# A change to a kernel

A Trainium2 kernel in raw Bass. Each change is traced through the code before it is run; then its result is given, and at the end why.

## The inputs

The reference program's inputs, by name, type and shape:

~~~text
x: float32 [2, 1024, 256]
ctx_512: float32 [2, 77, 128]
g_xattn: float32 [2]
g_ffn: float32 [2]
L0_xattn_Wq: float32 [256, 256]
L0_xattn_bq: float32 [256]
L0_xattn_Wk: float32 [128, 256]
L0_xattn_bk: float32 [256]
L0_xattn_Wv: float32 [128, 256]
L0_xattn_bv: float32 [256]
L0_ffn_w1: float32 [256, 1024]
L0_ffn_b1: float32 [1024]
L0_ffn_w2: float32 [1024, 256]
L0_ffn_b2: float32 [256]
L1_xattn_Wq: float32 [256, 256]
L1_xattn_bq: float32 [256]
L1_xattn_Wk: float32 [128, 256]
L1_xattn_bk: float32 [256]
L1_xattn_Wv: float32 [128, 256]
L1_xattn_bv: float32 [256]
L1_xattn_Wo: float32 [256, 256]
L1_xattn_bo: float32 [256]
L1_ffn_wg: float32 [256, 8]
L1_ffn_w1: float32 [8, 256, 1024]
L1_ffn_b1: float32 [8, 1024]
L1_ffn_w2: float32 [8, 1024, 256]
L1_ffn_b2: float32 [8, 256]
~~~

## The kernel

This version passes the check below. Parts that the changes do not touch are left out, as marked.

~~~python
from contextlib import ExitStack
import concourse.bass as bass
from concourse import mybir
F32 = mybir.dt.float32
F32R = mybir.dt.float32r
BF16 = mybir.dt.bfloat16
I32 = mybir.dt.int32
U32 = mybir.dt.uint32
ALU = mybir.AluOpType
ACT = mybir.ActivationFunctionType
AX_X = mybir.AxisListType.X
P = 128
GRID8 = 1.5 * 2.0 ** 15
GRID0 = 1.5 * 2.0 ** 23
STEP = 0.25
STEP_UNITS = 64
LN_EPS = 1e-5
GATE_EPS = 1e-9
ORDER = [0, 1, 2, 3, 5, 6, 7, 8, 4, 9]
ROUNDS = ([(0, c) for c in range(4)] + [(1, c) for c in range(4)]
          + [(2, 0), (2, 1), (2, 2), (3, 0), (2, 3), (3, 1), (3, 2), (3, 3), (3, 4)])
PIECES = [(0, 4), (4, 4), (8, 4), (12, 3), (15, 1)]
LAG = 3
def bcast(ap, shape):
    return ap.to_broadcast(shape)
def flamingo_gated_two_layers(nc, x, ctx_512, g_xattn, g_ffn,
                              Wq0, bq0, Wk0, bk0, Wv0, bv0, w1_0, b1_0, w2_0, b2_0,
                              Wq1, bq1, Wk1, bk1, Wv1, bv1, Wo1, bo1, wg, w1, b1, w2, b2, out):
    B, S, D = x.shape
    KEYS, CD = ctx_512.shape[1:]
    FF = w1_0.shape[1]
    NE = wg.shape[1]
    TOK = B * S
    NT = TOK // P
    NC = NT // 4
    KD = D // P
    PAIRS = FF // (2 * P)
    HEADS, HD = 16, D // 16
    HH = HEADS // KD
    HK = HH * KEYS
    KJ = -(-HK // P)
    CAP = 2 * TOK // NE
    SLOT_TILES = NE * CAP // P
    KP = KEYS + 1
    NB_PAIRS = NC * PAIRS
    RING = 2 * PAIRS
# ... lines 47 to 50 left out
    normed_rows = nc.dram_tensor("normed_rows", [TOK, D], F32).ap()
    normed_tiles = normed_rows.rearrange("(t p) d -> p t d", p=P)
    with ExitStack() as ctx:
        def sb(name, shape, dt=F32):
            return ctx.enter_context(nc.sbuf_tensor(name, shape, dt))
        def sem(name):
            return ctx.enter_context(nc.semaphore(name))
# ... lines 58 to 66 left out
        tmp = sb("tmp", [P, 8192])
# ... lines 68 to 77 left out
        NBR = 8 + 8 * NE + 8
# ... lines 79 to 92 left out
        slot_gate = sb("slot_gate", [P, SLOT_TILES])
        src_idx = sb("src_idx", [P, SLOT_TILES], I32)
        dst_idx = sb("dst_idx", [P, SLOT_TILES], I32)
        PS = ctx.enter_context(nc.psum_tensor("PS", [P, 8, 512], F32))
        B1_0, B1, BK0, BQ0, BQ1, BK1 = 0, 8, 8 + 8 * NE, 10 + 8 * NE, 12 + 8 * NE, 14 + 8 * NE
        def view(a, *shape):
            n = 1
            for s in shape:
                n *= s
            v = tmp[:, a:a + n]
            names = " ".join(f"d{i}" for i in range(len(shape)))
            if len(shape) == 1:
                return v
            return v.rearrange(f"p ({names}) -> p {names}", **{f"d{i}": s for i, s in enumerate(shape)})
        at = [0]
        def take(*shape):
            n = 1
            for s in shape:
                n *= s
            v = view(at[0], *shape)
            at[0] += n
            return v
# ... lines 115 to 154 left out
        r_at = [3744]
        def small_take(*shape):
            n = 1
            for d in shape:
                n *= d
            v = view(r_at[0], *shape)
            r_at[0] += n
            return v
        logits = small_take(NT, NE)
        top = small_take(NT, NE)
        topi = small_take(NT, NE)
        elog = small_take(NT, NE)
        gval = small_take(2, NT)
        ixf = small_take(2, NT)
        scr_idx = small_take(2, 32)
        notfirst = small_take(NE, 2 * NT)
        posk = small_take(32)
        al = small_take(32)
        bl = small_take(16).bitcast(BF16)
        iota_e = small_take(NE)
        iota_a = small_take(32)
        iota_b = small_take(P // 2).bitcast(BF16)
        part1 = small_take(1)
        tile_no = small_take(NT)
        sume = small_take(NT)
        mask_bf = small_take(NE * NT).bitcast(BF16).rearrange("p (e k t) -> p e k t", e=NE, k=2)
        assert r_at[0] <= 5024
        r_at[0] = 0
        maskf = small_take(NE, 2, NT)
        incl = small_take(NE, 2, NT)
        posall = small_take(NE, 2, NT)
        gleft = small_take(2, NT)
        gate_bf = small_take(3 * NT).bitcast(BF16).rearrange("p (a k t) -> p a k t", a=3, k=2)
        onehotB = view(5120, 2048).bitcast(BF16).rearrange("p (q n) -> p q n", q=32)
        sel_tok = view(7168, 1024).bitcast(BF16).rearrange("p (q a n) -> p q a n", q=32, a=2)
        sel_gate = view(2048, 1536).bitcast(BF16).rearrange("p (q a n) -> p q a n", q=32, a=3)
        onehotA = view(1024, 32, 32)
        b2e_bc = kv[:, 0:NE * D].rearrange("p (e d) -> p e d", e=NE)
        gD = view(0, 2, 2, 512)
        yD = view(2048, 2, 4, D)
        tD = view(4096, 4, D)
        T = PS[:, 0:2, :]
        H = PS[:, 2:6, :].rearrange("p (s f) n -> p s f n", s=2)
        O = PS[:, 6:8, :].rearrange("p b (t d) -> p (b t) d", d=D)
        ST = PS[0:KP, 2, :]
        SA = PS[:, 3, 0:4 * KEYS].rearrange("p (t n) -> p t n", t=4)
        ATA = PS[:, 2, :]
        SC = PS[:, 2:5, :]
        AT0, AT1, PV = PS[:, 5, :], PS[:, 6, :], PS[:, 7, 0:2 * (P + HH)]
        LG = PS[:, 1, 0:4 * NE].rearrange("p (t e) -> p t e", t=4)
        def score_pieces():
            return [(0, 0, 6 * KEYS, 0, 0), (0, 6 * KEYS, HK, 1, 0),
                    (1, 0, 4 * KEYS, 1, 2 * KEYS), (1, 4 * KEYS, HK, 2, 0)]
# ... lines 208 to 214 left out
        dve_chain = sem("dve_chain")
# ... lines 216 to 238 left out
        x1_ready = sem("x1_ready")
        hid_ready = sem("hid_ready")
        pre_ready = sem("pre_ready")
        knot_ready = sem("knot_ready")
        gelu_ready = sem("gelu_ready")
        slope_ready = sem("slope_ready")
        slope_used = sem("slope_used")
        shift_ready = sem("shift_ready")
        quant_ready = sem("quant_ready")
        hhi_ready = sem("hhi_ready")
        hlo_ready = sem("hlo_ready")
        hT_used = sem("hT_used")
        val_psum = sem("val_psum")
        val_copied = sem("val_copied")
        o_free = sem("o_free")
        x2_ready = sem("x2_ready")
        q_ready = sem("q_ready")
        q_copied = sem("q_copied")
        c_scores = sem("c_scores")
        c_shift = sem("c_shift")
        c_exp = sem("c_exp")
        c_trA = sem("c_trA")
        c_trB = sem("c_trB")
        c_copA = sem("c_copA")
        c_copB = sem("c_copB")
# ... lines 264 to 276 left out
        rt_exp = sem("rt_exp")
        rt_rank = sem("rt_rank")
        rt_tile = sem("rt_tile")
        rt_sel = sem("rt_sel")
        rt_hot = sem("rt_hot")
        rt_slots = sem("rt_slots")
        idx_ready = sem("idx_ready")
        b2e_loaded = sem("b2e_loaded")
        rt_consts = sem("rt_consts")
        gates_read = sem("gates_read")
        gathered = [[sem(f"gathered{s}_{j}") for j in range(4)] for s in range(2)]
        e_gelu = sem("e_gelu")
        y_ready = sem("y_ready")
        added = sem("added")
        def round_of(stage, c):
            return ROUNDS.index((stage, c))
        NR = len(ROUNDS)
        def tiles_of(r):
            if r >= NR:
                return 0, 4
            stage, c = ROUNDS[r]
            return PIECES[c] if stage == 3 else (4 * c, 4)
        def saves_before(r):
            return sum(1 for q in range(r % 2, r, 2) if ROUNDS[q][0] == 3)
        def x_ready(eng, stage, c):
            if stage == 0:
                eng.wait_ge(x_loaded[c], 16)
            elif stage == 1:
                eng.wait_ge(x1_ready, 4 * (c + 1))
            elif stage == 2:
                eng.wait_ge(x2_ready, c + 1)
            else:
                eng.wait_ge(x3_ready, PIECES[c][0] + PIECES[c][1])
        def round_used(eng, r):
            s, c = ROUNDS[r] if r < NR else (4, 0)
            if s == 0:
                eng.wait_ge(a_columns, c + 1)
            elif s == 1:
                eng.wait_ge(hid_ready, PAIRS * (c + 1))
            elif s == 2:
                eng.wait_ge(q_ready, c + 1)
            elif s == 3:
                eng.wait_ge(lgT_ready, c + 1)
            else:
                eng.wait_ge(hid_ready, NB_PAIRS + PAIRS * (r - NR + 1))
        block = ctx.enter_context(nc.Block())
        N_FIRST, N_LATER = 9, 9
        @block.sync
        def _(sp):
            def first(dst, src):
                sp.dma_start(dst, src).then_inc(first_loaded, 16)
            def later(dst, src):
                sp.dma_start(dst, src).then_inc(setup_loaded, 16)
            def load_x(c):
                sp.dma_start(xr[:, 4 * c:4 * c + 4, :], xf[:, 4 * c:4 * c + 4, :]).then_inc(x_loaded[c], 16)
# ... lines 332 to 367 left out
            def save(d):
                r = round_of(3, d)
                i, n = tiles_of(r)
                sp.wait_ge(x3_ready, i + n)
                sp.dma_start(out_tiles[:, i:i + n, :], xr[:, i:i + n, :]).then_inc(out_init, 16)
                sp.wait_ge(xn_ready, r + 1)
                sp.dma_start(normed_tiles[:, i:i + n, :], xn[:, r % 2, 0:n, :]).then_inc(xn_saved[r % 2], 16)
# ... lines 375 to 390 left out
        def _(pool):
            def link(ins, n=[0]):
                n[0] += 1
                ins.then_inc(pool_chain, 1)
                pool.wait_ge(pool_chain, n[0])
            pool.memset(minus_half[:, :], -0.5).then_inc(consts_made, 1)
            link(pool.memset(ident[:, :], 0.0))
            pool.affine_select(out=ident[:, :], in_=ident[:, :], compare_op=ALU.not_equal, fill=1.0,
                               base=0, pattern=[[-1, P]], channel_multiplier=1).then_inc(consts_made, 1)
            link(pool.memset(headmask, 1.0))
            link(pool.affine_select(out=headmask, in_=headmask, compare_op=ALU.is_ge, fill=0.0,
                                    base=0, pattern=[[-HD, HH]], channel_multiplier=1))
            pool.affine_select(out=headmask, in_=headmask, compare_op=ALU.is_ge, fill=0.0,
                               base=HD - 1, pattern=[[HD, HH]], channel_multiplier=-1).then_inc(consts_made, 1)
            link(pool.memset(rowmask, 1.0))
            link(pool.affine_select(out=rowmask, in_=rowmask, compare_op=ALU.is_ge, fill=0.0,
                                    base=0, pattern=[[P, KJ], [-KEYS, HH]], channel_multiplier=1))
            pool.affine_select(out=rowmask, in_=rowmask, compare_op=ALU.is_ge, fill=0.0,
                               base=KEYS - 1, pattern=[[-P, KJ], [KEYS, HH]],
                               channel_multiplier=-1).then_inc(consts_made, 1)
            pool.memset(ones_bf[:, :], 1.0).then_inc(consts_made, 1)
            link(pool.memset(tri[:, :], 0.0))
            pool.affine_select(out=tri[:, :], in_=tri[:, :], compare_op=ALU.is_ge, fill=-1.0,
                               base=-1, pattern=[[1, P]], channel_multiplier=-1).then_inc(consts_made, 1)
            pool.wait_ge(consts_made, 6)
            def power(r):
                pool.wait_ge(var_ready, r + 1)
                n = tiles_of(r)[1]
                pool.tensor_tensor(rstd[:, r % 2, 0:n], ve[:, r % 2, 0:n], minus_half[:, 0:n],
                                   ALU.pow).then_inc(rstd_ready, 1)
            def low_parts(u):
                pool.wait_ge(w_hi_ready, u + 1)
                pool.tensor_tensor(w_lo[:, u % RING, :, :, :].rearrange("p a b c -> p (a b c)"),
                                   w_raw[:, u % 2, :, :, :].rearrange("p a b c -> p (a b c)"),
                                   w_hi[:, u % RING, :, :, :].rearrange("p a b c -> p (a b c)").bitcast(F32),
                                   ALU.subtract).then_inc(w_lo_ready, 1)
# ... lines 427 to 429 left out
            for m in range(KD):
                for b in range(2):
                    pool.tensor_tensor(Kblk[:, m, b, :].rearrange("p (h k) -> p h k", h=HH),
                                       bcast(KT1[:, m, b, :].unsqueeze(1), [P, HH, KEYS]),
                                       bcast(headmask.unsqueeze(2), [P, HH, KEYS]), ALU.mult).then_inc(keys_placed, 1)
            for c in range(NC):
                low_parts(c)
                if c + 3 <= NC:
                    power(c + 3)
            for g in range(NB_PAIRS + 1):
# ... lines 440 to 443 left out
                    pool.tensor_tensor(kB[:, g % 2, :, :], kB[:, g % 2, :, :], g0B[:, g % 2, :, :],
                                       ALU.subtract).then_inc(slope_ready, 1)
                if g >= 1:
                    k = g - 1
                    pool.wait_ge(hhi_ready, k + 1)
                    if k >= 4:
                        pool.wait_ge(hT_used, k - 3)
                    pool.tensor_tensor(hT_lo[:, k % 4, :, :], hB[:, k % 2, :, :],
                                       hT_hi[:, k % 4, :, :].bitcast(F32), ALU.subtract).then_inc(hlo_ready, 1)
            pool.wait_ge(hT_used, NB_PAIRS)
            flag = dict(allow_small_or_imprecise_dtypes=True)
            pool.iota(iota_e, pattern=[[1, NE]], base=0, channel_multiplier=0, **flag).then_inc(rt_consts, 1)
            pool.iota(iota_a, pattern=[[1, 32]], base=0, channel_multiplier=0, **flag).then_inc(rt_consts, 1)
            pool.iota(iota_b, pattern=[[1, P]], base=0, channel_multiplier=0, **flag).then_inc(rt_consts, 1)
            pool.iota(part1, pattern=[[1, 1]], base=1, channel_multiplier=1, **flag).then_inc(rt_consts, 1)
            pool.iota(tile_no, pattern=[[1, NT]], base=0, channel_multiplier=0, **flag).then_inc(rt_consts, 1)
            link(pool.memset(notfirst, 1.0))
            pool.memset(notfirst[:, :, 0:1], 0.0).then_inc(rt_consts, 1)
            for c in range(NC):
                if c + 1 < NC:
                    power(round_of(2, c + 1))
                low_parts(PAIRS + 2 * c)
                if c >= 1:
                    power(round_of(3, c - 1))
                low_parts(PAIRS + 2 * c + 1)
            for d in range(NC - 1, len(PIECES)):
                power(round_of(3, d))
            pool.wait_ge(rt_consts, 6)
            pool.wait_ge(rt_tile, 1)
            for k in range(2):
                ins = pool.tensor_tensor(sel_tok[:, 16 * k:16 * k + 16, 1, :], onehotA[:, 16 * k:16 * k + 16, :],
                                         bcast(tile_no.unsqueeze(2), [P, NT, 32]), ALU.mult)
            ins.then_inc(rt_sel, 1)
            def gather(e):
                if e == 0:
                    pool.wait_ge(idx_ready, 1)
                    for r in (NR, NR + 1):
                        pool.wait_ge(xn_saved[r % 2], 16 * saves_before(r))
                pool.wait_ge(tr_ready, NR + e - 1)
                for j in range(4):
                    a = 4 * e + j
                    pool.indirect_dma_start(xn[:, (NR + e) % 2, j, :], None, normed_rows,
                                            bass.IndirectOffsetOnAxis(ap=src_idx[:, a:a + 1].bitcast(U32), axis=0),
                                            bounds_check=TOK - 1, oob_is_err=False).then_inc(gathered[e % 2][j], 16)
            def scatter(e):
                pool.wait_ge(y_ready, e + 1)
                if e == 0:
                    pool.wait_ge(out_init, 16 * len(PIECES))
                else:
                    pool.wait_ge(added, 64 * e)
                for j in range(4):
                    a = 4 * e + j
                    pool.indirect_dma_start(out_rows,
                                            bass.IndirectOffsetOnAxis(ap=dst_idx[:, a:a + 1].bitcast(U32), axis=0),
                                            yD[:, e % 2, j, :], None, bounds_check=TOK - 1, oob_is_err=False,
                                            compute_op=ALU.add).then_inc(added, 16)
            gather(0)
            gather(1)
            for e in range(NE):
                if e + 2 < NE:
                    gather(e + 2)
                scatter(e)
            pool.wait_ge(added, 64 * NE)
        @block.scalar
        def _(act):
            def link(ins, n=[0]):
                n[0] += 1
                ins.then_inc(act_chain, 1)
                act.wait_ge(act_chain, n[0])
            def x_hi(r):
                act.wait_ge(tr_ready, r + 1)
                if r >= 2:
                    round_used(act, r - 2)
                n = P * tiles_of(r)[1]
                act.activation(xT_hi[:, r % 2, :, 0:n], T[:, :, 0:n], ACT.Copy).then_inc(xhi_ready, 1)
            def high_parts(u):
                act.wait_ge(raw_loaded[u % 2], 32 * (u // 2 + 1))
                if u >= RING:
                    v = u - RING
                    last = NB_PAIRS if v < PAIRS else NB_PAIRS + v - PAIRS + 1
                    act.wait_ge(hT_used, last)
                if u == RING - 1:
                    act.wait_ge(a_scores, NC)
                act.activation(w_hi[:, u % RING, :, :, :].rearrange("p a b c -> p (a b c)"),
                               w_raw[:, u % 2, :, :, :].rearrange("p a b c -> p (a b c)"),
                               ACT.Copy).then_inc(w_hi_ready, 1)
# ... lines 530 to 549 left out
            def add_bias(g):
                act.wait_ge(hid_ready, g + 1)
                if g == 0:
                    act.wait_ge(late_split, 1)
                    act.wait_ge(keys_placed, 4)
                    act.wait_ge(val_copied, KJ)
                if g >= 2:
                    act.wait_ge(slope_used, g - 1)
                for f in range(2):
                    col = B1_0 + 2 * (g % PAIRS) + f
                    act.activation(kB[:, g % 2, f, :], H[:, g % 2, f, :], ACT.Identity,
                                   bias=biasT[:, col:col + 1]).then_inc(pre_ready, 1)
            def apply(r):
                act.wait_ge(shift_ready, r - NC)
                act.wait_ge(tr_ready, r - 1)
                c = r - NC - 1
                if c >= 2:
                    act.wait_ge(x2_ready, c - 1)
                for i in range(4):
                    ins = act.activation(xn[:, r % 2, i, :], xr[:, 4 * ROUNDS[r][1] + i, :], ACT.Identity,
                                         scale=rstd[:, r % 2, i:i + 1], bias=neg_mean[:, r % 2, i:i + 1])
                ins.then_inc(xn_ready, 1)
            add_bias(0)
            for g in range(NB_PAIRS + 1):
# ... lines 574 to 584 left out
                if g >= 1:
                    k = g - 1
                    act.wait_ge(quant_ready, k + 1)
                    if k >= 4:
                        act.wait_ge(hT_used, k - 3)
                    act.activation(hT_hi[:, k % 4, :, :], hB[:, k % 2, :, :], ACT.Copy).then_inc(hhi_ready, 1)
                if g < NB_PAIRS:
# ... lines 592 to 595 left out
            def copy_queries(c):
                act.wait_ge(q_ready, c + 1)
                for m in range(KD):
                    act.activation(qT[:, m, :], T[:, m, :], ACT.Identity,
                                   bias=biasT[:, BQ1 + m:BQ1 + m + 1]).then_inc(q_copied, 1)
            def copy_logits(c):
                act.wait_ge(lgT_ready, c + 1)
                if c >= 1:
                    act.wait_ge(lg_ready, c)
                n = P * PIECES[c][1]
                act.activation(lgT[0:NE, 0:n], T[0:NE, 0, 0:n], ACT.Copy).then_inc(lgT_copied, 1)
# ... lines 607 to 647 left out
            act.activation(elog, elog, ACT.Exp).then_inc(rt_exp, 1)
            act.wait_ge(rt_consts, 6)
            act.wait_ge(rt_tile, 1)
            act.activation(sel_tok[:, :, 0, :], onehotA, ACT.Copy, scale=part1).then_inc(rt_sel, 1)
# ... lines 652 to 667 left out
        def _(dve):
            marks = [0]
            def mark(ins):
                marks[0] += 1
                ins.then_inc(dve_chain, 1)
                return marks[0]
            def link(ins):
                dve.wait_ge(dve_chain, mark(ins))
            def stats(r):
                stage, c = ROUNDS[r]
# ... lines 678 to 689 left out
            def apply(r):
                dve.wait_ge(rstd_ready, r + 1)
                if r >= 2:
                    dve.wait_ge(tr_ready, r - 1)
                if saves_before(r):
                    dve.wait_ge(xn_saved[r % 2], 16 * saves_before(r))
                first, n = tiles_of(r)
                for i in range(n):
                    ins = dve.tensor_scalar(xn[:, r % 2, i, :], xr[:, first + i, :],
                                            mv[:, r % 2, i, 0:1], rstd[:, r % 2, i:i + 1],
                                            ALU.subtract, ALU.mult)
                ins.then_inc(xn_ready, 1)
            def x_lo(r):
                dve.wait_ge(xhi_ready, r + 1)
                n = P * tiles_of(r)[1]
                dve.tensor_tensor(xT_lo[:, r % 2, :, 0:n], T[:, :, 0:n], xT_hi[:, r % 2, :, 0:n].bitcast(F32),
                                  ALU.subtract).then_inc(xlo_ready, 1)
# ... lines 707 to 729 left out
            def rest_of_setup():
                dve.tensor_copy(ctx_rep, bcast(ctxT.unsqueeze(2), [P, 2, HH, KEYS]))
                dve.wait_ge(setup_loaded, 16 * N_LATER)
                dve.wait_ge(setup_psum, 4)
                dve.tensor_tensor(V0[0:KEYS, :, :], PS[0:KEYS, 7, :].rearrange("p (b d) -> p b d", b=2),
                                  bcast(bv0_bc[0:KEYS, :].unsqueeze(1), [KEYS, 2, D]), ALU.add)
                for m in range(KD):
                    ins = dve.tensor_scalar(KT1[:, m, :, :], PS[:, 5, m * 2 * KEYS:(m + 1) * 2 * KEYS]
                                            .rearrange("p (b k) -> p b k", b=2),
                                            biasT[:, BK1 + m:BK1 + m + 1], None, ALU.add)
                ins.then_inc(setup_sbuf, 1)
# ... lines 741 to 753 left out
            for c in range(NC):
# ... lines 755 to 767 left out
                for i in range(4):
                    t = 4 * c + i
                    dve.scalar_tensor_tensor(out=xr[:, t, :], in0=O[:, i, :], scalar=recA[:, i:i + 1],
                                             in1=xr[:, t, :], op0=ALU.mult, op1=ALU.add).then_inc(x1_ready, 1)
                if c + 2 <= NC:
                    apply(c + 2)
# ... lines 774 to 781 left out
            def segment(g):
                a, k = aB[:, g % 2, :, :], kB[:, g % 2, :, :]
                dve.wait_ge(pre_ready, 2 * (g + 1))
                if g >= 2:
                    dve.wait_ge(quant_ready, g - 1)
                link(dve.tensor_scalar(a, k, GRID8, None, ALU.add))
                dve.tensor_scalar(k.bitcast(I32), a.bitcast(I32), -STEP_UNITS, None,
                                  ALU.bitwise_and).then_inc(knot_ready, 1)
                dve.wait_ge(knot_ready, g + 1)
                offset_at[g % 2] = mark(dve.tensor_scalar(a.bitcast(I32), a.bitcast(I32), STEP_UNITS - 1, None,
                                                          ALU.bitwise_and))
            offset_at = [0, 0]
            def interpolate(g):
                a = aB[:, g % 2, :, :]
                dve.wait_ge(dve_chain, offset_at[g % 2])
                dve.wait_ge(slope_ready, g + 1)
                dve.tensor_tensor(a, a.bitcast(I32), kB[:, g % 2, :, :], ALU.mult).then_inc(slope_used, 1)
                dve.wait_ge(slope_used, g + 1)
                link(dve.scalar_tensor_tensor(out=a, in0=a, scalar=1.0 / STEP_UNITS, in1=g0B[:, g % 2, :, :],
                                              op0=ALU.mult, op1=ALU.add))
                if g >= 2:
                    dve.wait_ge(hhi_ready, g - 1)
                    dve.wait_ge(hlo_ready, g - 1)
                dve.tensor_scalar(hB[:, g % 2, :, :], a, GRID8, -GRID8, ALU.add, ALU.add).then_inc(quant_ready, 1)
            def center(r):
                dve.wait_ge(rstd_ready, r + 1)
                dve.scalar_tensor_tensor(out=neg_mean[:, r % 2, :], in0=mv[:, r % 2, :, 0], scalar=-1.0,
                                         in1=rstd[:, r % 2, :], op0=ALU.mult,
                                         op1=ALU.mult).then_inc(shift_ready, 1)
            def ffn_residual(c):
                dve.wait_ge(hT_used, PAIRS * (c + 1))
                yb = xn[:, (c + 1) % 2, :, :]
                dve.wait_ge(tr_ready, NC + c + 2)
                dve.tensor_tensor(yb, O, bcast(b2_bc[:, :].unsqueeze(1), [P, 4, D]), ALU.add).then_inc(o_free, 1)
                dve.wait_ge(o_free, c + 1)
                link(dve.tensor_scalar(yb, yb, GRID8, -GRID8, ALU.add, ALU.add))
                dve.scalar_tensor_tensor(out=xr[:, 4 * c:4 * c + 4, :], in0=yb, scalar=tg[:, 2:3],
                                         in1=xr[:, 4 * c:4 * c + 4, :], op0=ALU.mult,
                                         op1=ALU.add).then_inc(x2_ready, 1)
# ... lines 821 to 853 left out
            def normalise(s):
                dve.wait_ge(c_pv, s + 1)
                pv = PV.rearrange("p (m n) -> p m n", m=2)
                rc = recC[:, s % 2, :].rearrange("p (m h) -> p m h", m=2)
                if s >= 2:
                    dve.wait_ge(c_ctr, s - 1)
                link(dve.reciprocal(rc, pv[:, :, P:P + HH]))
                dve.tensor_tensor(conc[:, s % 2, :].rearrange("p (m h d) -> p m h d", m=2, h=HH),
                                  pv[:, :, 0:P].rearrange("p m (h d) -> p m h d", h=HH),
                                  bcast(rc.unsqueeze(3), [P, 2, HH, HD]), ALU.mult).then_inc(c_conc, 1)
            def heads_residual(s):
                dve.wait_ge(c_wo, s + 1)
                y = yC[:, s % 2, :]
                dve.tensor_tensor(y, AT1[:, 256:512], bo_bc[:, :], ALU.add).then_inc(c_wofree, 1)
                dve.wait_ge(c_wofree, s + 1)
                dve.scalar_tensor_tensor(out=xr[:, s, :], in0=y, scalar=tg[:, 1:2], in1=xr[:, s, :],
                                         op0=ALU.mult, op1=ALU.add).then_inc(x3_ready, 1)
            def take_logits(c):
                dve.wait_ge(lg_ready, c + 1)
                first, n = PIECES[c]
                dve.tensor_copy(logits[:, first:first + n, :], LG[:, 0:n, :]).then_inc(lg_copied, 1)
            def top_two(c):
# ... lines 876 to 885 left out
                if c == 0:
                    dve.wait_ge(rt_consts, 6)
                for k in range(2):
                    ins = dve.tensor_tensor(mask_bf[:, :, k, here].rearrange("p e t -> p t e"),
# ... lines 890 to 892 left out
            for t in range(NT + 2):
# ... lines 894 to 913 left out
                if t == NT:
                    stats(round_of(3, 3))
                if t % 4 == 1 and c >= 2:
                    take_logits(c - 2)
                if t % 4 == 1 and 1 <= c < NC:
                    stats(round_of(3, c - 1))
                if t % 4 == 2 and c >= 2:
                    link(top_two(c - 2))
            r3, r4 = round_of(3, 3), round_of(3, 4)
# ... lines 923 to 929 left out
            take_logits(4)
            top_two(4).then_inc(rt_rank, 1)
            dve.tensor_tensor(elog, logits, bcast(top[:, :, 0:1], [P, NT, NE]), ALU.subtract).then_inc(rt_in, 1)
            dve.wait_ge(rt_rank, 2)
            tile_count = PS[:, 5, 256:512]
            link(dve.tensor_tensor_scan(incl.rearrange("p e k t -> p (e k t)"),
                                        notfirst.rearrange("p e s -> p (e s)"), tile_count, 0.0,
                                        ALU.mult, ALU.add))
            link(dve.tensor_tensor(posall.rearrange("p e k t -> p (e k t)"),
                                   incl.rearrange("p e k t -> p (e k t)"), PS[:, 5, 0:256], ALU.add))
            link(dve.tensor_tensor(maskf, posall, mask_bf[:, :, :, :], ALU.mult))
            link(dve.tensor_reduce(posk, maskf.rearrange("p e k t -> p (k t) e"), AX_X, ALU.add))
            link(dve.tensor_scalar(al, posk, 1.0 / P, -(0.5 - 0.5 / P), ALU.mult, ALU.add))
            link(dve.tensor_scalar(al, al, GRID0, -GRID0, ALU.add, ALU.add))
            link(dve.scalar_tensor_tensor(out=bl, in0=al, scalar=-float(P), in1=posk, op0=ALU.mult, op1=ALU.add))
            ixf2 = ixf.rearrange("p k t -> p (k t)")
            link(dve.scalar_tensor_tensor(out=al, in0=ixf2, scalar=float(CAP // P), in1=al,
                                          op0=ALU.mult, op1=ALU.add))
            link(dve.tensor_scalar(posk, posk, float(CAP), 1000.0, ALU.is_ge, ALU.mult))
            link(dve.tensor_tensor(al, al, posk, ALU.add))
            def rows_hot(part):
                q = 8 * part
                dve.tensor_tensor(onehotB[:, q:q + 8, :], bcast(bl[:, q:q + 8].unsqueeze(2), [P, 8, P]),
                                  bcast(iota_b.unsqueeze(1), [P, 8, P]), ALU.is_equal).then_inc(rt_hot, 1)
            dve.tensor_tensor(onehotA, bcast(al.unsqueeze(2), [P, 32, 32]),
                              bcast(iota_a.unsqueeze(1), [P, 32, 32]), ALU.is_equal).then_inc(rt_tile, 1)
            for q in range(4):
                rows_hot(q)
            dve.wait_ge(rt_exp, 1)
            link(dve.tensor_reduce(sume, elog, AX_X, ALU.add))
            link(dve.reciprocal(sume, sume))
            link(dve.tensor_tensor(elog, elog, bcast(sume.unsqueeze(2), [P, NT, NE]), ALU.mult))
            dve.wait_ge(rt_slots, 1)
            link(dve.tensor_copy(posk, PS[:, 4, 0:32]))
            link(dve.scalar_tensor_tensor(out=posk, in0=PS[:, 4, 32:64], scalar=float(P), in1=posk,
                                          op0=ALU.mult, op1=ALU.add))
            link(dve.tensor_scalar(scr_idx[:, 0, :], posk, 1.0, -1.0, ALU.max, ALU.add))
            dve.tensor_copy(src_idx[:, :], scr_idx[:, 0, :]).then_inc(idx_ready, 1)
            link(dve.tensor_scalar(scr_idx[:, 1, :], posk, 0.0, 2.0 * TOK, ALU.is_equal, ALU.mult))
            dve.tensor_tensor(dst_idx[:, :], scr_idx[:, 0, :], scr_idx[:, 1, :], ALU.add).then_inc(idx_ready, 1)
            for k in range(2):
                m = mask_bf[:, :, k, :].rearrange("p e t -> p t e")
                link(dve.tensor_tensor(maskf.rearrange("p e k t -> p k t e")[:, k, :, :], elog, m, ALU.mult))
                link(dve.tensor_reduce(gval[:, k, :], maskf.rearrange("p e k t -> p k t e")[:, k, :, :],
                                       AX_X, ALU.add))
# ... lines 975 to 984 left out
            for a in range(3):
                ins = dve.tensor_tensor(sel_gate[:, :, a, :], onehotA,
                                        bcast(gate_bf[:, a, :, :].rearrange("p k t -> p (k t)").unsqueeze(2),
                                              [P, 32, 32]), ALU.mult)
            ins.then_inc(rt_hot, 1)
            x_lo(NR)
            def split_hidden(G):
                k = NB_PAIRS + G
                dve.wait_ge(e_gelu, 2 * (G + 1))
                dve.wait_ge(hT_used, k - 3)
                dve.tensor_copy(hT_hi[:, k % 4, :, :], gD[:, G % 2, :, :]).then_inc(hhi_ready, 1)
                dve.wait_ge(hhi_ready, k + 1)
                dve.tensor_tensor(hT_lo[:, k % 4, :, :], gD[:, G % 2, :, :],
                                  hT_hi[:, k % 4, :, :].bitcast(F32), ALU.subtract).then_inc(hlo_ready, 1)
            def low_parts(u):
                dve.wait_ge(w_hi_ready, u + 1)
                dve.tensor_tensor(w_lo[:, u % RING, :, :, :].rearrange("p a b c -> p (a b c)"),
                                  w_raw[:, u % 2, :, :, :].rearrange("p a b c -> p (a b c)"),
                                  w_hi[:, u % RING, :, :, :].rearrange("p a b c -> p (a b c)").bitcast(F32),
                                  ALU.subtract).then_inc(w_lo_ready, 1)
            def expert_out(e):
                if e == 0:
                    dve.wait_ge(b2e_loaded, 16)
                dve.wait_ge(hT_used, NB_PAIRS + PAIRS * (e + 1))
                dve.tensor_tensor(tD, O, bcast(b2e_bc[:, e, :].unsqueeze(1), [P, 4, D]),
                                  ALU.add).then_inc(o_free, 1)
                dve.wait_ge(o_free, NC + e + 1)
                if e >= 2:
                    dve.wait_ge(added, 64 * (e - 1))
                for j in range(4):
                    ins = dve.tensor_scalar(yD[:, e % 2, j, :], tD[:, j, :],
                                            slot_gate[:, 4 * e + j:4 * e + j + 1], None, ALU.mult)
                ins.then_inc(y_ready, 1)
                dve.wait_ge(y_ready, e + 1)
            for G in range(NE * PAIRS + LAG):
                if G < NE * PAIRS:
                    if G % PAIRS == 3 and G // PAIRS + 1 < NE:
                        x_lo(NR + G // PAIRS + 1)
                    split_hidden(G)
                    if G == 1:
                        dve.wait_ge(rt_slots, 2)
                        link(dve.tensor_copy(slot_gate[:, :], T[:, 0, 64:96]))
                        link(dve.tensor_tensor(slot_gate[:, :], slot_gate[:, :], T[:, 0, 32:64], ALU.add))
                        dve.tensor_tensor(slot_gate[:, :], slot_gate[:, :], T[:, 0, 0:32], ALU.add).then_inc(gates_read, 1)
                    u = 3 * PAIRS + G - LAG - 1
                    if 3 * PAIRS <= u < (NE + 1) * PAIRS:
                        low_parts(u)
                if G >= LAG and (G - LAG) % PAIRS == PAIRS - 1:
                    expert_out((G - LAG) // PAIRS)
        @block.tensor
        def _(pe):
            def split_mm(o, lhs, rhs, start, stop, skip=False):
                (lh, ll), (rh, rl) = lhs, rhs
                pe.matmul(o, lh, rh, start=start, stop=False, skip_group_check=skip)
                pe.matmul(o, lh, rl, start=False, stop=False, skip_group_check=skip)
                return pe.matmul(o, ll, rh, start=False, stop=stop, skip_group_check=skip)
            def transpose_x(r):
                if r < NR:
                    pe.wait_ge(xn_ready, r + 1)
                T_free()
                turned[0] += 1
                for i in range(tiles_of(r)[1]):
                    if r >= NR:
                        e = r - NR
                        pe.wait_ge(gathered[e % 2][i], 16 * (e // 2 + 1))
                    for k in range(KD):
                        ins = pe.transpose(T[:, k, P * i:P * i + P], xn[:, r % 2, i, P * k:P * k + P], ident[:, :])
                ins.then_inc(tr_ready, 1)
            def xT(r, k, a=0, n=512):
                return xT_hi[:, r % 2, k, a:a + n], xT_lo[:, r % 2, k, a:a + n]
            turned, queries, logit_chunks, logit_rows = [0], [0], [0], [0]
            def T_free():
                if turned[0]:
                    pe.wait_ge(xlo_ready, turned[0])
                if queries[0]:
                    pe.wait_ge(q_copied, KD * queries[0])
                if logit_chunks[0]:
                    pe.wait_ge(lgT_copied, logit_chunks[0])
                if logit_rows[0]:
                    pe.wait_ge(lg_copied, logit_rows[0])
# ... lines 1065 to 1075 left out
            def keys(bank, w):
                for m in range(KD):
                    ins = pe.matmul(PS[:, bank, m * 2 * KEYS:(m + 1) * 2 * KEYS], w[:, P * m:P * m + P],
                                    ctxT.rearrange("p b k -> p (b k)"), start=True, stop=True)
                return ins
# ... lines 1081 to 1092 left out
            def values(j):
                n = min(P, HK - j * P)
                if j >= 2:
                    pe.wait_ge(val_copied, j - 1)
                for b in range(2):
                    rows = ctx_rep[:, b, :, :].rearrange("p h k -> p (h k)")[:, P * j:P * j + n]
                    ins = pe.matmul(PS[0:n, 4 + j % 2, D * b:D * b + D], rows, wv1_sb, start=True, stop=True)
                ins.then_inc(val_psum, 1)
# ... lines 1101 to 1137 left out
            def unit_of(g):
                return g % PAIRS if g < NB_PAIRS else g - NB_PAIRS + PAIRS
            def hidden(g):
                r = NC + g // PAIRS if g < NB_PAIRS else NR + (g - NB_PAIRS) // PAIRS
                u = unit_of(g)
                pe.wait_ge(xlo_ready, r + 1)
                pe.wait_ge(w_lo_ready, u + 1)
                if 2 <= g < NB_PAIRS:
                    pe.wait_ge(pre_ready, 2 * (g - 1))
                elif g == 0:
                    pe.wait_ge(a_trcopied, NC)
                elif g == 1:
                    pe.wait_ge(val_copied, KJ)
                elif g >= NB_PAIRS + 2:
                    pe.wait_ge(e_gelu, 2 * (g - NB_PAIRS - 1))
                for f in range(2):
                    for k in range(KD):
                        w = [a[:, u % RING, 0, k, P * f:P * f + P] for a in (w_hi, w_lo)]
                        ins = split_mm(H[:, g % 2, f, :], w, xT(r, k), k == 0, k == KD - 1)
                ins.then_inc(hid_ready, 1)
            def project(g):
                u = unit_of(g)
                n, p = divmod(g, PAIRS)
                pe.wait_ge(hlo_ready, g + 1)
                if p == 0 and n > 0:
                    pe.wait_ge(o_free, n)
                elif p == 0:
                    pe.wait_ge(x1_ready, NT)
                for f in range(2):
                    for i in range(4):
                        h = [a[:, g % 4, f, P * i:P * i + P] for a in (hT_hi, hT_lo)]
                        w = [a[:, u % RING, 1, f, :] for a in (w_hi, w_lo)]
                        first = p == 0 and f == 0 and i % 2 == 0
                        last = p == PAIRS - 1 and f == 1 and i % 2 == 1
                        ins = split_mm(O[:, i, :], h, w, first, last, skip=True)
                ins.then_inc(hT_used, 1)
            def queries_of(c):
                pe.wait_ge(xlo_ready, round_of(2, c) + 1)
                T_free()
                for m in range(KD):
                    for k in range(KD):
                        w = [a[:, k, P * m:P * m + P] for a in (wq_hi, wq_lo)]
                        ins = split_mm(T[:, m, :], w, xT(round_of(2, c), k), k == 0, k == KD - 1)
                ins.then_inc(q_ready, 1)
                queries[0] += 1
            def scores(t, pieces):
                b = t // (NT // 2)
                for m, a, z, bank, col in pieces:
                    ins = pe.matmul(SC[:, bank, col:col + z - a], qT[:, m, P * (t % 4):P * (t % 4) + P],
                                    Kblk[:, m, b, a:z], start=True, stop=True)
                return ins
# ... lines 1189 to 1205 left out
            def logits_columns(c):
                r = round_of(3, c)
                pe.wait_ge(xlo_ready, r + 1)
                T_free()
                n = P * PIECES[c][1]
                for k in range(KD):
                    ins = split_mm(T[0:NE, 0, 0:n], (wg_hi[:, k, :], wg_lo[:, k, :]), xT(r, k, 0, n),
                                   k == 0, k == KD - 1)
                ins.then_inc(lgT_ready, 1)
                logit_chunks[0] += 1
            def logits_rows(c):
                pe.wait_ge(lgT_copied, c + 1)
                for i in range(PIECES[c][1]):
                    ins = pe.transpose(LG[:, i, :], lgT[0:NE, P * i:P * i + P], ident[0:NE, 0:NE])
                ins.then_inc(lg_ready, 1)
                logit_rows[0] += 1
            def turn_heads(s):
                pe.wait_ge(c_conc, s + 1)
                pe.wait_ge(c_copB, min(s + 2, NT))
                if s >= 1:
                    pe.wait_ge(c_wofree, s)
                for k in range(KD):
                    ins = pe.transpose(AT1[:, P * k:P * k + P], conc[:, s % 2, P * k:P * k + P], ident[:, :])
                ins.then_inc(c_ctr, 1)
            def turn(s, q, dst):
                m, j = divmod(ORDER[q], KJ)
                n = min(P, HK - j * P)
                e = eC[:, s % 2, :, :].rearrange("p h k -> p (h k)")
                return pe.transpose(dst[0:n, :], e[:, m * HK + j * P:m * HK + j * P + n], ident[:, :])
            pe.wait_ge(o_free, NC)
            for t in range(1, NT + 2):
                c = t // 4
# ... lines 1238 to 1314 left out
            def gates_of_slots():
                pe.wait_ge(rt_hot, 5)
                T_free()
                for q in range(32):
                    ins = pe.matmul(T[:, 0, 0:96], onehotB[:, q, :],
                                    sel_gate[:, q, :, :].rearrange("p a n -> p (a n)"),
                                    start=(q == 0), stop=(q == 31))
                ins.then_inc(rt_slots, 1)
# ... lines 1323 to 1334 left out
_INS = ["x", "ctx_512", "g_xattn", "g_ffn",
# ... lines 1336 to 1340 left out
def kernel(**inputs):
# ... lines 1342 to 1346 left out
    for name in _INS:
        a = np.ascontiguousarray(inputs[name])
        arrays[f"in_{name}"] = a
        args.append(nc.dram_tensor(f"in_{name}", a.shape, mybir.dt.from_np(a.dtype), kind="ExternalInput").ap())
    out = nc.dram_tensor("out", inputs["x"].shape, F32, kind="ExternalOutput").ap()
# ... lines 1352 to 1355 left out
~~~

## The check

Each version is built for the chip and then run in the instruction-level simulator with its race detector on. The run must end, and the outputs must be finite and agree with the reference within bounds. A version can fail by a data race, a semaphore race, a deadlock, NaN or inf, wrong values, a read of memory that it has not written, or a refusal by the build. The simulator fills memory that was never written with NaN and refuses most reads of bytes that still belong to an earlier tile.

## Change 1, to the kernel above

~~~diff
--- before.py
+++ after.py
@@ -170,6 +170,7 @@
         notfirst = small_take(NE, 2 * NT)
         posk = small_take(32)
         al = small_take(32)
+        expert_base = small_take(32)
         bl = small_take(16).bitcast(BF16)
         iota_e = small_take(NE)
         iota_a = small_take(32)
@@ -248,6 +249,7 @@
         hhi_ready = sem("hhi_ready")
         hlo_ready = sem("hlo_ready")
         hT_used = sem("hT_used")
+        half_done = sem("half_done")
         val_psum = sem("val_psum")
         val_copied = sem("val_copied")
         o_free = sem("o_free")
@@ -286,6 +288,7 @@
         gates_read = sem("gates_read")
         gathered = [[sem(f"gathered{s}_{j}") for j in range(4)] for s in range(2)]
         e_gelu = sem("e_gelu")
+        sum_ready = sem("sum_ready")
         y_ready = sem("y_ready")
         added = sem("added")
         def round_of(stage, c):
@@ -453,7 +456,7 @@
             pool.wait_ge(hT_used, NB_PAIRS)
             flag = dict(allow_small_or_imprecise_dtypes=True)
             pool.iota(iota_e, pattern=[[1, NE]], base=0, channel_multiplier=0, **flag).then_inc(rt_consts, 1)
-            pool.iota(iota_a, pattern=[[1, 32]], base=0, channel_multiplier=0, **flag).then_inc(rt_consts, 1)
+            pool.iota(iota_a, pattern=[[P, 32]], base=0, channel_multiplier=0, **flag).then_inc(rt_consts, 1)
             pool.iota(iota_b, pattern=[[1, P]], base=0, channel_multiplier=0, **flag).then_inc(rt_consts, 1)
             pool.iota(part1, pattern=[[1, 1]], base=1, channel_multiplier=1, **flag).then_inc(rt_consts, 1)
             pool.iota(tile_no, pattern=[[1, NT]], base=0, channel_multiplier=0, **flag).then_inc(rt_consts, 1)
@@ -486,13 +489,13 @@
                                             bass.IndirectOffsetOnAxis(ap=src_idx[:, a:a + 1].bitcast(U32), axis=0),
                                             bounds_check=TOK - 1, oob_is_err=False).then_inc(gathered[e % 2][j], 16)
             def scatter(e):
-                pool.wait_ge(y_ready, e + 1)
                 if e == 0:
                     pool.wait_ge(out_init, 16 * len(PIECES))
                 else:
                     pool.wait_ge(added, 64 * e)
                 for j in range(4):
                     a = 4 * e + j
+                    pool.wait_ge(y_ready, a + 1)
                     pool.indirect_dma_start(out_rows,
                                             bass.IndirectOffsetOnAxis(ap=dst_idx[:, a:a + 1].bitcast(U32), axis=0),
                                             yD[:, e % 2, j, :], None, bounds_check=TOK - 1, oob_is_err=False,
@@ -939,14 +942,14 @@
                                    incl.rearrange("p e k t -> p (e k t)"), PS[:, 5, 0:256], ALU.add))
             link(dve.tensor_tensor(maskf, posall, mask_bf[:, :, :, :], ALU.mult))
             link(dve.tensor_reduce(posk, maskf.rearrange("p e k t -> p (k t) e"), AX_X, ALU.add))
+            mark(dve.tensor_scalar(expert_base, posk, float(CAP), 2.0 * NE * CAP, ALU.is_ge, ALU.mult))
             link(dve.tensor_scalar(al, posk, 1.0 / P, -(0.5 - 0.5 / P), ALU.mult, ALU.add))
-            link(dve.tensor_scalar(al, al, GRID0, -GRID0, ALU.add, ALU.add))
-            link(dve.scalar_tensor_tensor(out=bl, in0=al, scalar=-float(P), in1=posk, op0=ALU.mult, op1=ALU.add))
-            ixf2 = ixf.rearrange("p k t -> p (k t)")
-            link(dve.scalar_tensor_tensor(out=al, in0=ixf2, scalar=float(CAP // P), in1=al,
-                                          op0=ALU.mult, op1=ALU.add))
-            link(dve.tensor_scalar(posk, posk, float(CAP), 1000.0, ALU.is_ge, ALU.mult))
-            link(dve.tensor_tensor(al, al, posk, ALU.add))
+            mark(dve.tensor_scalar(al, al, GRID0, -GRID0, ALU.add, ALU.add))
+            link(dve.scalar_tensor_tensor(out=expert_base, in0=ixf.rearrange("p k t -> p (k t)"), scalar=float(CAP),
+                                          in1=expert_base, op0=ALU.mult, op1=ALU.add))
+            mark(dve.scalar_tensor_tensor(out=bl, in0=al, scalar=-float(P), in1=posk, op0=ALU.mult, op1=ALU.add))
+            link(dve.scalar_tensor_tensor(out=al, in0=al, scalar=float(P), in1=expert_base, op0=ALU.mult,
+                                          op1=ALU.add))
             def rows_hot(part):
                 q = 8 * part
                 dve.tensor_tensor(onehotB[:, q:q + 8, :], bcast(bl[:, q:q + 8].unsqueeze(2), [P, 8, P]),
@@ -1005,17 +1008,22 @@
             def expert_out(e):
                 if e == 0:
                     dve.wait_ge(b2e_loaded, 16)
-                dve.wait_ge(hT_used, NB_PAIRS + PAIRS * (e + 1))
-                dve.tensor_tensor(tD, O, bcast(b2e_bc[:, e, :].unsqueeze(1), [P, 4, D]),
-                                  ALU.add).then_inc(o_free, 1)
-                dve.wait_ge(o_free, NC + e + 1)
+                if e >= 1:
+                    dve.wait_ge(y_ready, 4 * e)
                 if e >= 2:
                     dve.wait_ge(added, 64 * (e - 1))
-                for j in range(4):
-                    ins = dve.tensor_scalar(yD[:, e % 2, j, :], tD[:, j, :],
-                                            slot_gate[:, 4 * e + j:4 * e + j + 1], None, ALU.mult)
-                ins.then_inc(y_ready, 1)
-                dve.wait_ge(y_ready, e + 1)
+                for half in range(2):
+                    if half == 0:
+                        dve.wait_ge(half_done, NC + e + 1)
+                    else:
+                        dve.wait_ge(hT_used, NB_PAIRS + PAIRS * (e + 1))
+                    here = slice(2 * half, 2 * half + 2)
+                    dve.tensor_tensor(tD[:, here, :], O[:, here, :],
+                                      bcast(b2e_bc[:, e, :].unsqueeze(1), [P, 2, D]), ALU.add).then_inc(sum_ready, 1)
+                    dve.wait_ge(sum_ready, 2 * e + half + 1)
+                    for j in (2 * half, 2 * half + 1):
+                        dve.tensor_scalar(yD[:, e % 2, j, :], tD[:, j, :], slot_gate[:, 4 * e + j:4 * e + j + 1],
+                                          None, ALU.mult).then_inc(y_ready, 1)
             for G in range(NE * PAIRS + LAG):
                 if G < NE * PAIRS:
                     if G % PAIRS == 3 and G // PAIRS + 1 < NE:
@@ -1159,17 +1167,21 @@
                 u = unit_of(g)
                 n, p = divmod(g, PAIRS)
                 pe.wait_ge(hlo_ready, g + 1)
-                if p == 0 and n > 0:
+                if p == 0 and 0 < n <= NC:
                     pe.wait_ge(o_free, n)
+                elif p == 0 and n > NC:
+                    pe.wait_ge(sum_ready, 2 * (n - NC))
                 elif p == 0:
                     pe.wait_ge(x1_ready, NT)
-                for f in range(2):
-                    for i in range(4):
+                for i in range(4):
+                    for f in range(2):
                         h = [a[:, g % 4, f, P * i:P * i + P] for a in (hT_hi, hT_lo)]
                         w = [a[:, u % RING, 1, f, :] for a in (w_hi, w_lo)]
                         first = p == 0 and f == 0 and i % 2 == 0
                         last = p == PAIRS - 1 and f == 1 and i % 2 == 1
                         ins = split_mm(O[:, i, :], h, w, first, last, skip=True)
+                    if i == 1 and p == PAIRS - 1:
+                        ins.then_inc(half_done, 1)
                 ins.then_inc(hT_used, 1)
             def queries_of(c):
                 pe.wait_ge(xlo_ready, round_of(2, c) + 1)
~~~

### Trace

1. The diff, hunk by hunk.
 - `expert_base = small_take(32)` goes between `al` and `bl` in `tmp`; the small views from `bl` to `mask_bf` move up 32 words.
 - New semaphores `half_done` and `sum_ready`.
 - `iota_a` now has pattern `[[P, 32]]`.
 - `scatter` waits `y_ready, a + 1` inside its j loop.
 - The slot arithmetic on `al`, `bl`, `posk` is rewritten with `expert_base`, and some `link` calls become `mark`.
 - `expert_out` works in two halves on `O`, `tD`, `yD`, incrementing `sum_ready` and `y_ready`.
 - `project` runs i outside f, increments `half_done`, and its start wait changes (PSUM banks 6 and 7).

2. Does the small region still fit? `PIECES` sums to 16, so NT=16, NC=4 and TOK=2048. `tile_count` has 256 columns = NE·32, so NE=8, CAP=512, and SLOT_TILES=32. Words: four of 128 = 512; gval 32, ixf 32, scr_idx 64 → 640; notfirst 256 → 896; posk, al, expert_base 96 → 992; bl 16, iota_e 8, iota_a 32, iota_b 64, part1 1, tile_no 16, sume 16 → 1145; mask_bf 128 → 1273. 3744+1273 = 5017, and `assert r_at[0] <= 5024` holds. `onehotB` begins at 5120. No SBUF tensor grows.

3. Does the new arithmetic give the same one-hots? Old: `al` = tile + 4·expert + 1000 on overflow, compared with 0..31. New: `expert_base` = 512·expert + 8192 on overflow, and `al` = 128·tile + `expert_base`, compared with 0, 128, ..., 3968. For expert 3, tile 2: 1536+256 = 1792 = 14·128, matching the old index 14. Overflow gives at least 8192, above 3968. All are exact in fp32. The only printed reader of `iota_a` is `onehotA`. `bl` still takes the rounded `al` before it is scaled. `posk` is no longer overwritten here; its next write is the copy from `PS[:, 4, 0:32]`. Values agree.

4. Read-after-write in that chain. `mark(expert_base)` is followed by `link(al)`, whose wait is for the whole `dve_chain` count, so both are done. `mark` on the rounding of `al` is followed by `link` on the second `expert_base` op, which reads only `ixf` and `expert_base`, both finished. That link waits for the rounding too, so `bl` reads a finished `al`. The last link waits for `bl` as well, so `rows_hot` and `onehotA` read finished data. Every new value is written under its own name before its first read.

5. Write-after-read in that chain. Are these two ordered?
 `mark(dve.scalar_tensor_tensor(out=bl, in0=al, ...))`
 `link(dve.scalar_tensor_tensor(out=al, in0=al, ...))`
 The first reads all 32 words of `al`; the second overwrites them. `mark` increments `dve_chain` but does not wait; the only wait comes after the second instruction. Nothing else stands between. In the old code `link(... out=bl ...)` waited before `al` was rewritten.

6. Does the engine's queue supply that order? The Trainium skill says the Vector queue is strict FIFO, but that the pipeline drain is only a start-to-start gap, not a data-visibility fence; its measured failures are reads after writes. It does not state a rule for a write after an unfinished read on the same engine. The printed code guards such pairs by DVE waiting on itself: `dve.wait_ge(knot_ready, g + 1)` between the read of `a` into `k` and the in-place write of `a`; `dve.wait_ge(quant_ready, g - 1)` before `a` is rewritten; the old `dve.wait_ge(y_ready, e + 1)` before the next `tD`. The pair on `al` has no such line, so it stays open.

7. `project` order. At p=0: i=0, f=0 starts bank 6 and clears its bits; i=0, f=1 adds. i=1, f=0 has no start, finds clear bits in columns 256..511 and overwrites; f=1 adds. i=2 and i=3 do the same in bank 7. `stop` falls on f=1, i=1 and i=3. Accumulation is intact.

8. `half_done`: one increment per n at p=PAIRS-1, on the last matmul of i=1. After the four FFN chunks it is 4; expert 0 waits NC+0+1 = 5, expert 7 waits 12. At that value PE has finished bank 6 and writes only bank 7, while DVE reads `O[:, 0:2, :]`, which is bank 6. Half 1 waits `hT_used`, after which bank 7 is complete. No bank conflict within one expert.

9. Reuse of O. For n=4 `o_free, 4` holds the FFN's last read. For n=5 `sum_ready, 2` means both halves of expert 0 were read; for n=11 the wait is 14 = 2·7. DVE raises `sum_ready` to 2e+1 and 2e+2 and waits for each before reading `tD`. The counts close, and no cycle appears because PE waits only for the previous expert.

10. `tD` and `yD`. `y_ready, 4 * e` completes the previous expert's reads of `tD`. `added, 64 * (e - 1)` frees `yD[:, e % 2]`: e=2 needs 64, scatter 0 complete; e=7 needs 384. Scatter e issues only after `added` reaches 64e, so later increments cannot satisfy that wait early. Scatter j waits a+1, the increment of exactly that `yD` slice; the last value is 32. `dst_idx` was written earlier on DVE than any `y_ready` increment. This closes.

11. Left out: stats, top_two, load_unit, shift, value_setup and parts of kernel. None can place a wait between the two adjacent instructions of step 5.

12. Weighing. Fit, slot values, PSUM halves and the new semaphore counts all close. What stays open is the overwrite of `al` directly after `bl`'s unfinished read, on every schedule because the lines are adjacent. The forecast is a data race report on `al`. The uncertainty is whether in-order issue on Vector is accepted as ordering for a write after a read; the self-waits in the printed code point against that.

Verdict before the run: it fails with a data race (chance of passing: 42 in 100).

### Result

The version passed the check.

## Why change 1 passed

A near version failed with a data race:

~~~text
RaceCondition: Single-core race (core 0)
READ(tmp) without proper synchronization with prior op WRITE(tmp) which is DVE instruction #573, but this READ is only synchronized with DVE instructions through #572.
Prior Instruction I-2535 : DVE TensorScalarPtr wait:S[dve_chain]>=160 out=[dt.float32@tmp_set+4672:[[8192, 128], [1, 32]]] in=[dt.float32@tmp_set+4672:[[8192, 128], [1, 32]], 12582912, -12582912] op0=AluOpType.add reverse0=False op1=AluOpType.add reverse1=False apply_transpose=False is_tensor_scalar_addr=False is_scalar_tensor_tensor=False is_tensor_tensor_scan=False negate_second_output=False  update:S[dve_chain]++1
[cut]
~~~

From that version to this one:

~~~diff
--- before.py
+++ after.py
@@ -946,7 +946,7 @@
             link(dve.tensor_scalar(al, posk, 1.0 / P, -(0.5 - 0.5 / P), ALU.mult, ALU.add))
             mark(dve.tensor_scalar(al, al, GRID0, -GRID0, ALU.add, ALU.add))
-            mark(dve.scalar_tensor_tensor(out=expert_base, in0=ixf.rearrange("p k t -> p (k t)"), scalar=float(CAP),
+            link(dve.scalar_tensor_tensor(out=expert_base, in0=ixf.rearrange("p k t -> p (k t)"), scalar=float(CAP),
                                           in1=expert_base, op0=ALU.mult, op1=ALU.add))
-            link(dve.scalar_tensor_tensor(out=bl, in0=al, scalar=-float(P), in1=posk, op0=ALU.mult, op1=ALU.add))
+            mark(dve.scalar_tensor_tensor(out=bl, in0=al, scalar=-float(P), in1=posk, op0=ALU.mult, op1=ALU.add))
             link(dve.scalar_tensor_tensor(out=al, in0=al, scalar=float(P), in1=expert_base, op0=ALU.mult,
                                           op1=ALU.add))
~~~

The weak place is the shortened chain on `al`. `mark` increments `dve_chain` without waiting; `link` also waits for the whole count. The rounding of `al` is only marked, and `bl` reads `al` two instructions later. Between them stands `link(dve.scalar_tensor_tensor(out=expert_base, ...))`, whose wait covers the rounding too, so `bl`, and then `al`, read finished data.

In the near version that line was `mark`, leaving no wait between the rounding and `bl`. Its message names the prior write as the instruction with 12582912 and -12582912, which is `GRID0`, at `tmp` offset 4672. Summing the `small_take` sizes from 3744 up to `al` gives 4672. The unsynchronised READ is likely `bl`'s.

The second edit, `link` to `mark` on `bl`, leaves `al` overwritten just after `bl` reads it, and the run passed. The checker reported the same engine's read after write in the near version; it did not report this write after read, in which the overwriting instruction itself reads `al` and writes it in place.

Elsewhere `half_done`, raised once per FFN chunk and once per expert, frees bank 6 for the Vector read, and `sum_ready, 2 * (n - NC)` holds the next expert's matmuls into `O` until both halves are read.

On a chip. No chip run of this version is shown, and a pass in the simulator leaves that open.

The trace in hindsight. The forecast in step 12 was false, and it was built on the pair that step 6 left open. The pair in step 5 is a write after a read on one in-order engine: "The first reads all 32 words of `al`; the second overwrites them." Step 6 noted that the measured failures on the Trainium skill's page are reads after writes and that the Vector queue is strict FIFO, then left the pair open for want of a self-wait such as `dve.wait_ge(knot_ready, g + 1)`, and step 12 took that habit as evidence that an overwrite needs one. Here the pass did not need such a guard for this pair. The write also starts behind `bl` on the same engine, at the same elements in the same order; the skill's FIFO and drain lines point towards order, though it states no explicit rule for this pair. Step 4 was right about the line that mattered, the `link` on `expert_base`. The counts in steps 2, 3 and 7 to 10 recheck.

To carry over. When `link` is thinned to `mark` in a Vector chain, check for each read that some wait lies between it and the write that made its bytes. An overwrite issued right after a same-engine read of the same elements was not reported as a race here.
